# A change to a kernel

A Trainium2 kernel in Tile. Each change is traced through the code before it is run; then its result is given, and at the end why.

## The kernel

This version passes the check below. Parts that the changes do not touch are left out, as marked.

~~~python
from contextlib import ExitStack
from itertools import chain
import concourse.bass as bass
import concourse.tile as tile
from concourse import mybir
from concourse.masks import make_identity
from concourse._compat import with_exitstack
F32 = mybir.dt.float32
HALF = mybir.dt.float32r
I32 = mybir.dt.int32
AF = mybir.ActivationFunctionType
ALU = mybir.AluOpType
AX = mybir.AxisListType
PSUM = bass.MemoryType.PSUM
DRAM = bass.MemoryType.DRAM
P = 128
EPS = 1e-5
ROUND = 12582912.0
LOG2E = 1.4426950408889634
LN2_HI = 0.693359375
LN2_LO = -2.12194440e-4
TWO_OVER_PI = 0.6366197723675814
# ... lines 23 to 25 left out
N_MOD = 10
SHIFT_A, SCALE_A, GATE_A, SHIFT_F, SCALE_F, GATE_F, SCALE_C, SHIFT_C, GAMMA, BETA = range(N_MOD)
V_D, V_B1, V_B2, V_LNG, V_LNB, V_BQ, V_BK, V_BV, V_BP = 40, 44, 60, 64, 68, 72, 76, 80, 84
V_LRE, V_LIM, V_STEP = 88, 89, 90
N_VECS = 91
# ... lines 31 to 52 left out
):
    nc = tc.nc
    NB, L, D = x.shape
    KC = D // P
    CH = 512
    TT = CH // P
    NCH = L // CH
    FC = w1.shape[1] // P
    NH, HD = 16, 32
    NG = D // P
    NKT = L // P
    NQ = L // CH
    const = ctx.enter_context(tc.tile_pool(name="const", bufs=1))
    small = ctx.enter_context(tc.tile_pool(name="small", bufs=2))
    dpool = ctx.enter_context(tc.tile_pool(name="dpool", bufs=1, space=DRAM))
    vec = const.tile([P, N_VECS], F32, name="vec")
    nc.sync.dma_start(vec, vecs)
    cond = const.tile([P, KC, NB], F32, name="cond")
    nc.sync.dma_start(cond, condT.rearrange("(k p) b -> p k b", p=P))
    ident = const.tile([P, P], F32, name="ident")
    make_identity(nc, ident)
    mod = const.tile([P, N_MOD, KC, NB], F32, name="mod")
    u_scale = const.tile([P, KC, NB], F32, name="u_scale")
    z_scale = const.tile([P, KC, NB], F32, name="z_scale")
    z_shift = const.tile([P, KC, NB], F32, name="z_shift")
    gate_b2 = const.tile([P, KC, NB], F32, name="gate_b2")
    s_scale = const.tile([P, KC, NB], F32, name="s_scale")
    s_shift = const.tile([P, KC, NB], F32, name="s_shift")
    x2 = [dpool.tile([L, D], F32, name=f"x2_{b}") for b in range(NB)]
    kd = [dpool.tile([2, D, L], F32, name=f"kd_{b}") for b in range(NB)]
    qd = [dpool.tile([2, D, L], F32, name=f"qd_{b}") for b in range(NB)]
    vd = [dpool.tile([L, D], F32, name=f"vd_{b}") for b in range(NB)]
    od = [dpool.tile([D, L], F32, name=f"od_{b}") for b in range(NB)]
    sd = [dpool.tile([NH, L], F32, name=f"sd_{b}") for b in range(NB)]
    invd = [dpool.tile([NH, L], F32, name=f"invd_{b}") for b in range(NB)]
    def per_feature(at):
        return vec[:, at : at + KC].unsqueeze(2).to_broadcast([P, KC, NB])
    def rsqrt(v, y, n):
        nc.vector.tensor_scalar(
            y.bitcast(I32), v.bitcast(I32), -0.5, float(0x5F3759DF), ALU.mult, ALU.add
        )
        for _ in range(3):
            a = small.tile([P, n], F32, name="rs_a", tag=f"rs_a{n}")
            nc.vector.tensor_mul(a, y, y)
            b = small.tile([P, n], F32, name="rs_b", tag=f"rs_b{n}")
            nc.vector.tensor_mul(b, a, v)
            c = small.tile([P, n], F32, name="rs_c", tag=f"rs_c{n}")
            nc.vector.tensor_scalar(c, b, -0.5, 1.5, ALU.mult, ALU.add)
            nc.vector.tensor_mul(y, y, c)
    def ln_stats(src, n, mean, rstd):
        mv = small.tile([P, n, 2], F32, name="ln_mv", tag=f"ln_mv{n}")
        for t in range(n):
            st = small.tile([P, 6], F32, name="ln_st", tag="ln_st", bufs=4)
            nc.vector.bn_stats(st, src[:, t, :])
            nc.vector.bn_aggr(mv[:, t, :], st)
        v = small.tile([P, n], F32, name="ln_v", tag=f"ln_v{n}")
        nc.vector.tensor_scalar(v, mv[:, :, 1], EPS, None, ALU.add)
        nc.vector.tensor_copy(mean, mv[:, :, 0])
        rsqrt(v, rstd, n)
    def normalise(dst, src, mean, rstd, t):
        nc.vector.tensor_scalar(
            dst, src, mean[:, t : t + 1], rstd[:, t : t + 1], ALU.subtract, ALU.mult
        )
    def to_features(dst, xn, scale, shift, b, psum, tag):
        for k in range(KC):
            pt = psum.tile([P, CH], F32, name="pt_tf", tag=tag)
            for t in range(TT):
                nc.tensor.transpose(pt[:, t * P : (t + 1) * P], xn[:, t, k * P : (k + 1) * P], ident)
            nc.scalar.activation(
                dst[:, k, :], pt, AF.Identity,
                bias=shift[:, k, b : b + 1], scale=scale[:, k, b : b + 1],
            )
    def halves(hi, lo, psum, bias):
        nc.scalar.activation(hi, psum, AF.Identity, bias=bias, scale=1.0)
        nc.vector.scalar_tensor_tensor(lo, psum, bias, hi.bitcast(F32), ALU.add, ALU.subtract)
    def along_rows(dst, cols, psum, tag):
        pt = psum.tile([P, CH], F32, name="pt_ar", tag=tag)
        for k in range(KC):
            nc.tensor.matmul(
                pt[:, k * P : (k + 1) * P], cols[k].to_broadcast([P, P]), ident,
                start=True, stop=True,
            )
        nc.scalar.copy(dst, pt)
    with ExitStack() as one:
        xpool = one.enter_context(tc.tile_pool(name="xpool", bufs=3))
        xnp = one.enter_context(tc.tile_pool(name="xnp", bufs=1))
        wts = one.enter_context(tc.tile_pool(name="wts", bufs=1))
        s5c = one.enter_context(tc.tile_pool(name="s5c", bufs=1))
        gates = one.enter_context(tc.tile_pool(name="gates", bufs=1))
        feat = one.enter_context(tc.tile_pool(name="feat", bufs=1))
        s5w = one.enter_context(tc.tile_pool(name="s5w", bufs=1))
        work = one.enter_context(tc.tile_pool(name="work", bufs=2))
        ps = one.enter_context(tc.tile_pool(name="ps", bufs=2, space=PSUM))
        def load_x(b, c):
            xt = xpool.tile([P, TT, D], F32, name=f"x_{b}_{c}", tag="x")
            nc.sync.dma_start(xt, x[b, c * CH : (c + 1) * CH, :].rearrange("(t p) d -> p t d", p=P))
            return xt
# ... lines 150 to 152 left out
        for m, (src, at) in enumerate(sources):
            wm = feat.tile([P, KC, D], F32, name="wm", tag=("zT", "hT", "uT")[m % 3])
            nc.sync.dma_start(wm, src[:, at : at + D].rearrange("(k p) f -> p k f", p=P))
            pm = ps.tile([P, CH], F32, name="pm", tag="ps")
            for k in range(KC):
                nc.tensor.matmul(pm[:NB, :], cond[:, k, :], wm[:, k, :], start=k == 0, stop=k == KC - 1)
            row = s5w.tile([NB, D], F32, name="row", tag=f"m{m % 2}")
            nc.scalar.copy(row, pm[:NB, :])
            pr = ps.tile([P, CH], F32, name="pr", tag="ps")
# ... lines 162 to 169 left out
        tmp = small.tile([P, KC, NB], F32, name="zs")
# ... lines 171 to 178 left out
        def col(name):
            return s5c.tile([P, 1], F32, name=name)
        def ts(dst, a, s1, s2, op0, op1=None):
            if op1 is None:
                nc.vector.tensor_scalar(dst, a, s1, None, op0)
            else:
                nc.vector.tensor_scalar(dst, a, s1, s2, op0, op1)
        def stt(dst, a, s, b, op0, op1):
            nc.vector.scalar_tensor_tensor(dst, a, s, b, op0, op1)
        def poly(dst, r, cs):
            ts(dst, r, cs[-1], None, ALU.mult)
            for c in reversed(cs[1:-1]):
                stt(dst, dst, c, r, ALU.add, ALU.mult)
            ts(dst, dst, cs[0], None, ALU.add)
        def exp_full(dst, a, n):
            q, k, r = col(f"{n}q"), col(f"{n}k"), col(f"{n}r")
            ts(q, a, 88.0, -87.0, ALU.min, ALU.max)
            ts(k, q, LOG2E, ROUND, ALU.mult, ALU.add)
            ts(k, k, ROUND, None, ALU.subtract)
            stt(r, k, -LN2_HI, q, ALU.mult, ALU.add)
            stt(r, k, -LN2_LO, r, ALU.mult, ALU.add)
            poly(dst, r, [1.0, 1.0, 1 / 2, 1 / 6, 1 / 24, 1 / 120, 1 / 720, 1 / 5040])
            e = s5c.tile([P, 1], I32, name=f"{n}e")
            ts(e, k, 127.0, 8388608.0, ALU.add, ALU.mult)
            nc.vector.tensor_mul(dst, dst, e.bitcast(F32))
# ... lines 204 to 229 left out
        t_re = s5c.tile([P, CH], F32, name="t_re")
        t_im = s5c.tile([P, CH], F32, name="t_im")
# ... lines 232 to 241 left out
        while n < CH:
            ta = s5c.tile([P, CH // 2], F32, name="ta")
            tb = s5c.tile([P, CH // 2], F32, name="tb")
# ... lines 245 to 267 left out
        bT_re = s5c.tile([P, KC, P], F32, name="bT_re")
        bT_im = s5c.tile([P, KC, P], F32, name="bT_im")
        c2_re = s5c.tile([P, D], F32, name="c2_re")
        c2_im = s5c.tile([P, D], F32, name="c2_im")
        diag_d = s5c.tile([P, KC, P], F32, name="diag_d")
        br = s5w.tile([P, D], F32, name="br", tag="m2")
        bi = s5w.tile([P, D], F32, name="bi", tag="m3")
# ... lines 275 to 278 left out
        bb_re = s5w.tile([P, D], F32, name="bb_re", tag="m4")
        bb_im = s5w.tile([P, D], F32, name="bb_im", tag="m5")
# ... lines 281 to 284 left out
        for dst, src in ((bT_re, bb_re), (bT_im, bb_im)):
            pb = ps.tile([P, CH], F32, name="pb", tag="ps")
# ... lines 287 to 293 left out
        w1_sb = wts.tile([P, KC, FC * P], F32, name="w1_sb")
        w2_sb = wts.tile([P, FC, D], F32, name="w2_sb")
# ... lines 296 to 304 left out
        for name, src in (("wk", w_kT), ("wq", w_qT), ("wv", w_vT)):
            w = wts.tile([P, KC, D], F32, name=name)
# ... lines 307 to 309 left out
        bv_row = wts.tile([P, D], F32, name="bv_row")
        along_rows(bv_row, [vec[:, V_BV + k : V_BV + k + 1] for k in range(KC)], ps, "ps")
        bp_row = wts.tile([P, D], F32, name="bp_row")
        along_rows(bp_row, [vec[:, V_BP + k : V_BP + k + 1] for k in range(KC)], ps, "ps")
        gate = {}
        last = {}
        def batch_gates(b):
            made = []
            for name, cols in (("gate_a", mod[:, GATE_A]), ("gate_f", mod[:, GATE_F]), ("gb2", gate_b2)):
                g = gates.tile([P, D], F32, name=f"{name}_{b}", tag=name)
                along_rows(g, [cols[:, k, b : b + 1] for k in range(KC)], ps, "ps")
                made.append(g)
            gate[b] = made
        def state_space(b, c):
            xc = xt[b, c]
            mean = small.tile([P, TT], F32, name="mean")
            rstd = small.tile([P, TT], F32, name="rstd")
            ln_stats(xc, TT, mean, rstd)
            xn = xnp.tile([P, TT, D], F32, name="xn")
# ... lines 329 to 331 left out
            uT = feat.tile([P, KC, CH], F32, name="uT")
# ... lines 333 to 335 left out
            for w in (bT_re, bT_im):
                pu = ps.tile([P, CH], F32, name="pu", tag="ps")
# ... lines 338 to 340 left out
            m = [s5w.tile([P, CH], F32, name=f"m{i}") for i in range(6)]
# ... lines 342 to 352 left out
            h_re = s5w.tile([P, CH], F32, name="h_re")
            h_im = s5w.tile([P, CH], F32, name="h_im")
# ... lines 355 to 360 left out
            for i, h in enumerate((h_re, h_im)):
                keep = small.tile([P, 1], F32, name=f"last{i}")
                nc.vector.tensor_copy(keep, h[:, CH - 1 : CH])
                last[b, i] = keep
            yield
            for t in range(TT):
                cols = slice(t * P, (t + 1) * P)
                pa = ps.tile([P, CH], F32, name="pa", tag="ps")
                nc.tensor.matmul(pa, h_re[:, cols], c2_re, start=True, stop=False)
                nc.tensor.matmul(pa, h_im[:, cols], c2_im, start=False, stop=False)
                for k in range(KC):
                    nc.tensor.matmul(
                        pa[:, k * P : (k + 1) * P], uT[:, k, cols], diag_d[:, k, :],
                        start=False, stop=k == KC - 1,
                    )
                g = work.tile([P, D], F32, name="gated")
                nc.vector.tensor_mul(g, pa, gate[b][0])
                nc.gpsimd.tensor_tensor(xc[:, t, :], xc[:, t, :], g, ALU.add)
                if t % 2:
                    yield
        def feed_forward(b, c, beside):
            xc = xt[b, c]
            mean = small.tile([P, TT], F32, name="mean")
            rstd = small.tile([P, TT], F32, name="rstd")
            ln_stats(xc, TT, mean, rstd)
            xn = xnp.tile([P, TT, D], F32, name="xn")
            for t in range(TT):
                normalise(xn[:, t, :], xc[:, t, :], mean, rstd, t)
                nc.gpsimd.tensor_tensor(xc[:, t, :], xc[:, t, :], gate[b][2], ALU.add)
            zT = feat.tile([P, KC, CH], F32, name="zT")
            to_features(zT, xn, z_scale, z_shift, b, ps, "ps")
            po = ps.tile([P, TT, D], F32, name="po", bufs=1)
            def second(f, hid):
                for t in range(TT):
                    nc.tensor.matmul(
                        po[:, t, :], hid[:, t * P : (t + 1) * P], w2_sb[:, f, :],
                        start=f == 0, stop=f == FC - 1,
                    )
            before = None
            for f in range(FC):
                ph = ps.tile([P, CH], F32, name="ph")
                for k in range(KC):
                    nc.tensor.matmul(
                        ph, w1_sb[:, k, f * P : (f + 1) * P], zT[:, k, :], start=k == 0, stop=k == KC - 1
                    )
                hid = work.tile([P, CH], F32, name="hid", bufs=3)
                nc.scalar.activation(
                    hid, ph, AF.Gelu_apprx_tanh, bias=vec[:, V_B1 + f : V_B1 + f + 1], scale=1.0
                )
                if before is not None:
                    second(*before)
                before = (f, hid)
                next(beside, None)
            second(*before)
            for t in range(TT):
                g = work.tile([P, D], F32, name="gated")
                nc.vector.tensor_mul(g, po[:, t, :], gate[b][1])
                nc.gpsimd.tensor_tensor(xc[:, t, :], xc[:, t, :], g, ALU.add)
            for _ in beside:
                pass
        def attention_inputs(b, c):
            xc = xt.pop((b, c))
            at = slice(c * CH, (c + 1) * CH)
            mean = small.tile([P, TT], F32, name="mean")
            rstd = small.tile([P, TT], F32, name="rstd")
            ln_stats(xc, TT, mean, rstd)
            xn = xnp.tile([P, TT, D], F32, name="xn")
            for t in range(TT):
                normalise(xn[:, t, :], xc[:, t, :], mean, rstd, t)
                nc.gpsimd.tensor_tensor(xc[:, t, :], xc[:, t, :], bp_row, ALU.add)
            nc.sync.dma_start(x2[b][at, :].rearrange("(t p) d -> p t d", p=P), xc)
            yield
            hT = feat.tile([P, KC, CH], F32, name="hT")
            to_features(hT, xn, s_scale, s_shift, b, ps, "ps")
            yield
            for w, bias, dst in ((wk, V_BK, kd[b]), (wq, V_BQ, qd[b])):
                for g in range(KC):
                    pk = ps.tile([P, CH], F32, name="pk", tag="ps")
                    for k in range(KC):
                        nc.tensor.matmul(
                            pk, w[:, k, g * P : (g + 1) * P], hT[:, k, :], start=k == 0, stop=k == KC - 1
                        )
                    hi = work.tile([P, CH], HALF, name="hi")
                    lo = work.tile([P, CH], HALF, name="lo", bufs=1)
                    halves(hi, lo, pk, vec[:, bias + g : bias + g + 1])
                    nc.sync.dma_start(dst[0, g * P : (g + 1) * P, at], hi.bitcast(F32))
                    nc.sync.dma_start(dst[1, g * P : (g + 1) * P, at], lo.bitcast(F32))
                    yield
            for t in range(TT):
                pv = ps.tile([P, CH], F32, name="pv", tag="ps")
                for k in range(KC):
                    nc.tensor.matmul(
                        pv, hT[:, k, t * P : (t + 1) * P], wv[:, k, :], start=k == 0, stop=k == KC - 1
                    )
                vt = work.tile([P, D], F32, name="vt", tag="gated")
                nc.vector.tensor_add(vt, pv, bv_row)
                nc.sync.dma_start(vd[b][c * CH + t * P : c * CH + (t + 1) * P, :], vt)
                yield
        batch_gates(order[0][0])
        for _ in state_space(*order[0]):
            pass
        behind = iter(())
        for i, (b, c) in enumerate(order):
            ahead = iter(())
            if i + 1 < len(order):
                after = order[i + 1]
                xt[after] = load_x(*after)
                if after[0] not in gate:
                    batch_gates(after[0])
                ahead = state_space(*after)
            feed_forward(b, c, chain(behind, ahead))
            behind = attention_inputs(b, c)
        for _ in behind:
            pass
    NX = 10
    NY = NKT - NX
    YW = NY * P // 2
    with ExitStack() as two:
        fixed = two.enter_context(tc.tile_pool(name="fixed", bufs=1))
        kpool = two.enter_context(tc.tile_pool(name="kpool", bufs=4))
        qpool = two.enter_context(tc.tile_pool(name="qpool", bufs=4))
        ring = two.enter_context(tc.tile_pool(name="ring", bufs=21))
        ppool = two.enter_context(tc.tile_pool(name="ppool", bufs=3))
        rows = two.enter_context(tc.tile_pool(name="rows", bufs=2))
        work = two.enter_context(tc.tile_pool(name="work2", bufs=2))
        ps = two.enter_context(tc.tile_pool(name="ps2", bufs=1, space=PSUM))
        dsum = two.enter_context(tc.tile_pool(name="dsum", bufs=3, space=DRAM))
        ISQ = 1.0 / float(D) ** 0.5
        NPAIR = NH // 2
        blocks = [(b, p, c) for b in range(NB) for p in range(NPAIR) for c in range(NQ)]
        kst, qst, shifts, runs, tops = {}, {}, {}, {}, {}
        kept, probs, outs = {}, {}, {}
        wp = fixed.tile([P, KC, D], F32, name="wp")
        nc.sync.dma_start(wp, w_pT.rearrange("(k p) f -> p k f", p=P))
        nc.gpsimd.tensor_scalar(wp, wp, ISQ, None, ALU.mult)
        vst = [fixed.tile([P, NKT, 3, HD], F32, name=f"v{i}") for i in range(2)]
        for v in vst:
            nc.gpsimd.memset(v[:, :, 1, :], 1.0)
        def load_k(i):
            b, p, _ = blocks[NQ * i]
            for e in range(2):
                f = slice(HD * (2 * p + e), HD * (2 * p + e + 1))
                ks = kpool.tile([P, L], HALF, name="ks")
                for r in range(4):
                    nc.sync.dma_start(ks[32 * r : 32 * r + 32, :].bitcast(F32), kd[b][r % 2, f, :])
                kst[i, e] = ks
        def load_q(n):
            b, p, c = blocks[n]
            qs = qpool.tile([P, 2, CH], HALF, name="qs")
            for e in range(2):
                f = slice(HD * (2 * p + e), HD * (2 * p + e + 1))
                for i in range(4):
                    at = slice(32 * i, 32 * i + 32)
                    nc.sync.dma_start(qs[at, e, :].bitcast(F32), qd[b][i // 2, f, c * CH : (c + 1) * CH])
            qst[n] = qs
        def load_v(i):
            b, p, _ = blocks[NQ * i]
            for e in range(2):
                f = slice(HD * (2 * p + e), HD * (2 * p + e + 1))
                nc.sync.dma_start(vst[i % 2][:, :, 2 * e, :], vd[b][:, f].rearrange("(t p) d -> p t d", p=P))
        def raw_scores(n, kt):
            s = ps.tile([P, 2, CH], F32, name="s", bufs=2)
            for e in range(2):
                nc.tensor.matmul(
                    s[:, e, :], kst[n // NQ, e][:, kt * P : (kt + 1) * P], qst[n][:, e, :],
                    start=True, stop=True,
                )
            return s
        def keep(n, kt):
            s = raw_scores(n, kt)
            x = ring.tile([P, 2, CH], F32, name="x")
            nc.scalar.copy(x, s)
            kept[n, kt] = x
            if kt == 1:
                runs[n] = rows.tile([P, 2, CH], F32, name="run")
            if kt > 0:
                nc.vector.tensor_tensor(runs[n], s, kept[n, 0] if kt == 1 else runs[n], ALU.max)
        def across(n, e, t):
            if (e, t) == (0, 0):
                tops[n] = small.tile([P, 2 * TT, 2], F32, name="top", bufs=3)
            m = ps.tile([P, 2, CH], F32, name="m")
            for i in range(2):
                k = NX * P + i * YW
                nc.tensor.matmul(
                    m[:, i, :YW], qst[n][:, e, t * P : (t + 1) * P], kst[n // NQ, e][:, k : k + YW],
                    start=True, stop=True,
                )
            j = e * TT + t
            nc.vector.tensor_reduce(tops[n][:, j, 0:1], m[:, :, :YW], AX.XY, ALU.max, negate=True)
        def turn_run(n, e):
            pt = ps.tile([P, TT, P], F32, name="pt_run", tag="pt")
            for t in range(TT):
                nc.tensor.transpose(pt[:, t, :], runs[n][:, e, t * P : (t + 1) * P], ident)
            nc.vector.tensor_reduce(tops[n][:, e * TT : (e + 1) * TT, 1], pt, AX.X, ALU.max, negate=True)
            if e == 1:
                neg = small.tile([P, 2 * TT], F32, name="neg", bufs=3)
                nc.vector.tensor_reduce(neg, tops[n], AX.X, ALU.min)
                tops[n] = neg
                runs.pop(n)
        def spread(n):
            pt = ps.tile([P, CH], F32, name="pt_neg", tag="pt")
            nc.tensor.transpose(pt[: 2 * TT, :P], tops.pop(n), ident)
            row = small.tile([2 * TT, P], F32, name="neg_row")
            nc.scalar.copy(row, pt[: 2 * TT, :P])
            flat = dsum.tile([1, 2 * CH], F32, name="flat")
            nc.sync.dma_start(flat.rearrange("o (t p) -> (o t) p", p=P), row)
            shift = rows.tile([P, 2, CH], F32, name="shift")
            nc.sync.dma_start(shift.rearrange("p e q -> p (e q)"), flat.to_broadcast([P, 2 * CH]))
            shifts[n] = shift
        def take_off(n, kt):
            x = kept[n, kt]
            nc.gpsimd.tensor_tensor(x, x, shifts[n], ALU.add)
        def make(n, kt):
            s = raw_scores(n, kt)
            x = ppool.tile([P, 2, CH], F32, name="pT")
            nc.vector.tensor_tensor(x, s, shifts[n], ALU.add)
            kept[n, kt] = x
        def exponentials(n, kt):
            x = kept.pop((n, kt))
            nc.scalar.activation(x, x, AF.Exp)
            probs[n, kt] = x
        def weighted(n, kt, first, final):
            if first:
                outs[n] = ps.tile([P, CH], F32, name="o")
            x = probs.pop((n, kt))
            v = vst[(n // NQ) % 2]
            for e in range(2):
                nc.tensor.matmul(
                    outs[n][64 * e : 64 * e + 64, :], v[:, kt, e : e + 2, :], x[:, e, :],
                    start=first, stop=final,
                )
            if final:
                b, p, c = blocks[n]
                raw = work.tile([P, CH], F32, name="raw")
                nc.scalar.copy(raw, outs.pop(n))
                cols = slice(c * CH, (c + 1) * CH)
                for e in range(2):
                    j = 2 * p + e
                    nc.sync.dma_start(od[b][HD * j : HD * j + HD, cols], raw[96 * e : 96 * e + 32, :])
                    nc.sync.dma_start(sd[b][j : j + 1, cols], raw[32 + 32 * e : 33 + 32 * e, :])
        held, ending = {}, {}
        def last_rows(b):
            g_row = rows.tile([P, D], F32, name="g_row", bufs=1)
            along_rows(g_row, [s_scale[:, k, b : b + 1] for k in range(KC)], ps, "pt")
            t_row = rows.tile([P, D], F32, name="t_row", bufs=1)
            along_rows(t_row, [s_shift[:, k, b : b + 1] for k in range(KC)], ps, "pt")
            ending[b] = g_row, t_row
        def fetch_sums(b, c):
            sm = small.tile([P, 64], F32, name="sm")
            nc.sync.dma_start(sm, sd[b][:, c * CH : (c + 1) * CH].rearrange("h (s i) -> h s i", i=64))
            held[b, c, "sm"] = sm
        def invert(b, c):
            sm = held.pop((b, c, "sm"))
            nc.vector.reciprocal(sm, sm)
            nc.sync.dma_start(invd[b][:, c * CH : (c + 1) * CH].rearrange("h (s i) -> h s i", i=64), sm)
        def fetch(b, qt):
            at = slice(qt * P, (qt + 1) * P)
            o4 = work.tile([P, NG, P], F32, name="o4")
            nc.sync.dma_start(o4, od[b][:, at].rearrange("(g r) q -> r g q", r=P))
            by = work.tile([P, NG, P], F32, name="by")
            heads = invd[b][:, at].rearrange("(g j) q -> j g q", j=4)
            for j in range(4):
                nc.sync.dma_start(
                    by[32 * j : 32 * j + 32, :, :], heads[j : j + 1, :, :].to_broadcast([32, NG, P])
                )
            xr = work.tile([P, D], F32, name="xr")
            nc.sync.dma_start(xr, x2[b][at, :])
            nc.gpsimd.tensor_tensor(o4, o4, by, ALU.mult)
            held[b, qt] = o4, xr
        def project(b, qt):
            o4, h = held[b, qt]
            if b == NB - 1:
                py = ps.tile([P, 2, CH], F32, name="py2", tag="m")[:, 0, :]
            else:
                py = ps.tile([P, CH], F32, name="py", tag="pt")
            for g in range(NG):
                nc.tensor.matmul(py, o4[:, g, :], wp[:, g, :], start=g == 0, stop=g == NG - 1)
            nc.vector.tensor_add(h, py, h)
            st = small.tile([P, 6], F32, name="st3")
            nc.vector.bn_stats(st, h)
            mv = small.tile([P, 2], F32, name="mv3", bufs=3)
            nc.vector.bn_aggr(mv, st)
            held[b, qt] = h, mv
        def deviation(b, qt):
            h, mv = held[b, qt]
            w = ps.tile([P, 3], F32, name="dev", tag="pt")
            v, c = w[:, 0:1], w[:, 1:2]
            half = small.tile([P, 1], F32, name="half3")
            y = small.tile([P, 1], F32, name="scale3", bufs=3)
            nc.vector.tensor_scalar(v, mv[:, 1:2], EPS, None, ALU.add)
            nc.vector.tensor_scalar(half, v, -0.5, None, ALU.mult)
            nc.vector.tensor_scalar(
                y.bitcast(I32), v.bitcast(I32), -0.5, float(0x5F3759DF), ALU.mult, ALU.add
            )
            for _ in range(3):
                nc.vector.tensor_scalar(c, y, y, half, ALU.mult, ALU.mult)
                nc.vector.scalar_tensor_tensor(y, c, 1.5, y, ALU.add, ALU.mult)
            shift = small.tile([P, 1], F32, name="shift3", bufs=3)
            nc.vector.tensor_scalar(c, mv[:, 0:1], y, None, ALU.mult)
            nc.vector.tensor_scalar(shift, c, -1.0, None, ALU.mult)
            held[b, qt] = h, y, shift
        def last_norm(b, qt):
            h, scale, shift = held.pop((b, qt))
            g_row, t_row = ending[b]
            z = ps.tile([P, CH], F32, name="z", tag="pt")
            nc.scalar.activation(z, h, AF.Identity, bias=shift, scale=scale)
            y = work.tile([P, D], F32, name="y", tag="by")
            nc.vector.tensor_tensor(y, z, g_row, ALU.mult)
            nc.gpsimd.tensor_tensor(h, h, t_row, ALU.add)
            nc.gpsimd.tensor_tensor(y, y, h, ALU.add)
            nc.sync.dma_start(out[b, qt * P : (qt + 1) * P, :], y)
        AHEAD = 15
        NP = 8
        twice = (3, 7)
        keeps, m = [], 0
        for i in range(NP):
            w = 2 if i in twice else 1
            keeps.append(list(range(m, m + w)))
            m += w
        uses, kx, ky = [], 0, NX
        for i in range(NP):
            if (i + AHEAD) % NP in twice:
                uses.append([kx, kx + 1])
                kx += 2
            else:
                uses.append([kx, ky])
                kx += 1
                ky += 1
        assert m == NX and kx == NX and ky == NKT
        due = {}
        def after(j, what, *args):
            due.setdefault(j, []).append((what, args))
        N = len(blocks)
        FIRST = -AHEAD - 8
        for i in range(N // NQ):
            after(max(FIRST, NP * NQ * i - AHEAD - 12), load_k, i)
            after(max(FIRST + 3, NP * NQ * i - 9), load_v, i)
        for n in range(N):
            after(max(FIRST + 1 + n, NP * n - AHEAD - 6), load_q, n)
            after(NP * n - AHEAD + NP + 1, turn_run, n, 0)
            after(NP * n - AHEAD + NP + 3, turn_run, n, 1)
            after(NP * n - AHEAD + NP + 4, spread, n)
        for b in range(NB):
            for c in range(NQ):
                n = (b * NPAIR + NPAIR - 1) * NQ + c
                j = NP * (n + 1) + 3
                after(j, fetch_sums, b, c)
                after(j + 2, invert, b, c)
                if b == NB - 1:
                    j, gap = j + 4, 2
                else:
                    j, gap = NP * (NPAIR * NQ * (b + 1) + 2 + 4 * c), 7
                if c == 0:
                    after(j, last_rows, b)
                for t in range(TT):
                    qt = c * TT + t
                    after(j + gap * t, fetch, b, qt)
                    after(j + gap * t + 3, project, b, qt)
                    after(j + gap * t + 4, deviation, b, qt)
                    after(j + gap * t + 5, last_norm, b, qt)
        with tc.manual_schedule():
            def run_due(j):
                for what, args in due.pop(j, ()):
                    what(*args)
            def block_at(j):
                n, i = divmod(j, NP)
                return (n, i) if 0 <= n < N else (None, i)
            for j in range(FIRST, NP * N + 2):
                run_due(j)
                n, i = block_at(j + AHEAD)
                todo = list(keeps[i]) if n is not None else []
                now, k = block_at(j)
                if now is not None and uses[k][1] >= NX:
                    make(now, uses[k][1])
                if n is not None:
                    across(n, i // TT, i % TT)
                if now is not None:
                    exponentials(now, uses[k][0])
                for kt in todo:
                    keep(n, kt)
                if now is not None:
                    exponentials(now, uses[k][1])
                n, i = block_at(j + 1)
                if n is not None:
                    for kt in uses[i]:
                        if kt < NX:
                            take_off(n, kt)
                n, i = block_at(j - 1)
                if n is not None:
                    for h, kt in enumerate(uses[i]):
                        weighted(n, kt, i == 0 and h == 0, i == NP - 1 and h == 1)
            for j in sorted(due):
                run_due(j)
def kernel(**inputs):
# ... lines 755 to 758 left out
    z, o = "L0_cond_", "L1_cond_"
    def cols(v):
        return v.reshape(-1, P).T
    wqkv = a[o + "Wqkv"].reshape(16, 32, 3, 512)
    bqkv = a[o + "bqkv"].reshape(16, 32, 3)
    vecs = np.concatenate(
        [cols(a[z + "bm"]), cols(a[z + "bc"]), cols(a[o + "bg"]), cols(a[o + "bb"]),
         cols(a[z + "D_diag"]), cols(a[z + "b1"]), cols(a[z + "b2"]),
         cols(a[o + "ln_g"]), cols(a[o + "ln_b"])]
        + [cols(bqkv[:, :, i].reshape(512)) for i in range(3)]
        + [cols(a[o + "bp"]), cols(a[z + "Lam_re"]), cols(a[z + "Lam_im"]), cols(a[z + "log_step"])],
        axis=1,
    )
# ... lines 772 to 792 left out
    args = [
        nc.dram_tensor(k, v.shape, mybir.dt.from_np(v.dtype), kind="ExternalInput").ap()
        for k, v in feeds.items()
    ]
    args.append(nc.dram_tensor("out_0", a["x"].shape, F32, kind="ExternalOutput").ap())
    with tile.TileContext(nc) as tc:
        tile_s5_block_then_sln_attention(tc, *args)
    return run_bass_kernel_spmd(nc, [feeds], core_ids=[0]).results[0]["out_0"]
~~~

## The check

Each version is built for the chip and then run in the instruction-level simulator with its race detector on. The run must end, and the outputs must be finite and agree with the reference within bounds. A version can fail by a data race, a semaphore race, a deadlock, NaN or inf, wrong values, a read of memory that it has not written, or a refusal by the build. The simulator fills memory that was never written with NaN and refuses most reads of bytes that still belong to an earlier tile. Tile gives a tile its slot at its first write; tiles of one tag take their slots in the order in which the code first writes them, while other ready work may be reordered; a deadlock over slots is found when the kernel is built.

## Change 1, to the kernel above

~~~diff
--- before.py
+++ after.py
@@ -480,7 +480,7 @@
         kpool = two.enter_context(tc.tile_pool(name="kpool", bufs=4))
         qpool = two.enter_context(tc.tile_pool(name="qpool", bufs=4))
         ring = two.enter_context(tc.tile_pool(name="ring", bufs=21))
-        ppool = two.enter_context(tc.tile_pool(name="ppool", bufs=3))
+        ppool = two.enter_context(tc.tile_pool(name="ppool", bufs=2))
         rows = two.enter_context(tc.tile_pool(name="rows", bufs=2))
         work = two.enter_context(tc.tile_pool(name="work2", bufs=2))
         ps = two.enter_context(tc.tile_pool(name="ps2", bufs=1, space=PSUM))
@@ -488,8 +488,17 @@
         ISQ = 1.0 / float(D) ** 0.5
         NPAIR = NH // 2
         blocks = [(b, p, c) for b in range(NB) for p in range(NPAIR) for c in range(NQ)]
+        u, v = NPAIR - 2, NPAIR - 1
+        blocks[-2 * NQ :] = [(NB - 1, p, c) for p, c in (
+            (u, 0), (u, 1), (u, 2), (v, 0), (v, 1), (v, 2), (u, 3), (v, 3))]
+        pairs, opens = [], []
+        for n, (b, p, _) in enumerate(blocks):
+            if (b, p) not in pairs:
+                pairs.append((b, p))
+                opens.append(n)
+        pair_of = [pairs.index((b, p)) for b, p, _ in blocks]
         kst, qst, shifts, runs, tops = {}, {}, {}, {}, {}
-        kept, probs, outs = {}, {}, {}
+        kept, probs, outs, ends = {}, {}, {}, {}
         wp = fixed.tile([P, KC, D], F32, name="wp")
         nc.sync.dma_start(wp, w_pT.rearrange("(k p) f -> p k f", p=P))
         nc.gpsimd.tensor_scalar(wp, wp, ISQ, None, ALU.mult)
@@ -497,7 +506,7 @@
         for v in vst:
             nc.gpsimd.memset(v[:, :, 1, :], 1.0)
         def load_k(i):
-            b, p, _ = blocks[NQ * i]
+            b, p = pairs[i]
             for e in range(2):
                 f = slice(HD * (2 * p + e), HD * (2 * p + e + 1))
                 ks = kpool.tile([P, L], HALF, name="ks")
@@ -514,7 +523,7 @@
                     nc.sync.dma_start(qs[at, e, :].bitcast(F32), qd[b][i // 2, f, c * CH : (c + 1) * CH])
             qst[n] = qs
         def load_v(i):
-            b, p, _ = blocks[NQ * i]
+            b, p = pairs[i]
             for e in range(2):
                 f = slice(HD * (2 * p + e), HD * (2 * p + e + 1))
                 nc.sync.dma_start(vst[i % 2][:, :, 2 * e, :], vd[b][:, f].rearrange("(t p) d -> p t d", p=P))
@@ -522,7 +531,7 @@
             s = ps.tile([P, 2, CH], F32, name="s", bufs=2)
             for e in range(2):
                 nc.tensor.matmul(
-                    s[:, e, :], kst[n // NQ, e][:, kt * P : (kt + 1) * P], qst[n][:, e, :],
+                    s[:, e, :], kst[pair_of[n], e][:, kt * P : (kt + 1) * P], qst[n][:, e, :],
                     start=True, stop=True,
                 )
             return s
@@ -542,7 +551,7 @@
             for i in range(2):
                 k = NX * P + i * YW
                 nc.tensor.matmul(
-                    m[:, i, :YW], qst[n][:, e, t * P : (t + 1) * P], kst[n // NQ, e][:, k : k + YW],
+                    m[:, i, :YW], qst[n][:, e, t * P : (t + 1) * P], kst[pair_of[n], e][:, k : k + YW],
                     start=True, stop=True,
                 )
             j = e * TT + t
@@ -583,7 +592,7 @@
             if first:
                 outs[n] = ps.tile([P, CH], F32, name="o")
             x = probs.pop((n, kt))
-            v = vst[(n // NQ) % 2]
+            v = vst[pair_of[n] % 2]
             for e in range(2):
                 nc.tensor.matmul(
                     outs[n][64 * e : 64 * e + 64, :], v[:, kt, e : e + 2, :], x[:, e, :],
@@ -596,8 +605,14 @@
                 cols = slice(c * CH, (c + 1) * CH)
                 for e in range(2):
                     j = 2 * p + e
-                    nc.sync.dma_start(od[b][HD * j : HD * j + HD, cols], raw[96 * e : 96 * e + 32, :])
                     nc.sync.dma_start(sd[b][j : j + 1, cols], raw[32 + 32 * e : 33 + 32 * e, :])
+                for e in range(2):
+                    j = 2 * p + e
+                    if n == len(blocks) - 1:
+                        dst = ends["o"][1][64 + HD * e : 64 + HD * e + HD, 1, :]
+                    else:
+                        dst = od[b][HD * j : HD * j + HD, cols]
+                    nc.sync.dma_start(dst, raw[96 * e : 96 * e + 32, :])
         held, ending = {}, {}
         def last_rows(b):
             g_row = rows.tile([P, D], F32, name="g_row", bufs=1)
@@ -605,14 +620,16 @@
             t_row = rows.tile([P, D], F32, name="t_row", bufs=1)
             along_rows(t_row, [s_shift[:, k, b : b + 1] for k in range(KC)], ps, "pt")
             ending[b] = g_row, t_row
-        def fetch_sums(b, c):
+        def fetch_sums(b, c, heads=slice(0, NH), width=64):
+            src = sd[b][heads, c * CH : (c + 1) * CH].rearrange("h (s i) -> h s i", i=width)
             sm = small.tile([P, 64], F32, name="sm")
-            nc.sync.dma_start(sm, sd[b][:, c * CH : (c + 1) * CH].rearrange("h (s i) -> h s i", i=64))
-            held[b, c, "sm"] = sm
-        def invert(b, c):
+            rows_used = src.shape[0] * src.shape[1]
+            nc.sync.dma_start(sm[:rows_used, :width], src)
+            held[b, c, "sm"] = sm[:rows_used, :width]
+        def invert(b, c, heads=slice(0, NH), width=64):
             sm = held.pop((b, c, "sm"))
             nc.vector.reciprocal(sm, sm)
-            nc.sync.dma_start(invd[b][:, c * CH : (c + 1) * CH].rearrange("h (s i) -> h s i", i=64), sm)
+            nc.sync.dma_start(invd[b][heads, c * CH : (c + 1) * CH].rearrange("h (s i) -> h s i", i=width), sm)
         def fetch(b, qt):
             at = slice(qt * P, (qt + 1) * P)
             o4 = work.tile([P, NG, P], F32, name="o4")
@@ -623,24 +640,33 @@
                 nc.sync.dma_start(
                     by[32 * j : 32 * j + 32, :, :], heads[j : j + 1, :, :].to_broadcast([32, NG, P])
                 )
-            xr = work.tile([P, D], F32, name="xr")
+            xr = work.tile([P, D], F32, name="xr", bufs=3)
             nc.sync.dma_start(xr, x2[b][at, :])
+            held[b, qt] = o4, by, xr
+        def divide(b, qt):
+            o4, by, xr = held[b, qt]
             nc.gpsimd.tensor_tensor(o4, o4, by, ALU.mult)
             held[b, qt] = o4, xr
-        def project(b, qt):
-            o4, h = held[b, qt]
-            if b == NB - 1:
+        def project(b, qt, groups=tuple(range(NG))):
+            o4, h, *py = held[b, qt]
+            if py:
+                py = py[0]
+            elif len(groups) == NG:
                 py = ps.tile([P, 2, CH], F32, name="py2", tag="m")[:, 0, :]
             else:
                 py = ps.tile([P, CH], F32, name="py", tag="pt")
-            for g in range(NG):
+            for g in groups:
                 nc.tensor.matmul(py, o4[:, g, :], wp[:, g, :], start=g == 0, stop=g == NG - 1)
+            held[b, qt] = o4, h, py
+            if groups[-1] == NG - 1:
+                held[b, qt] = h, moments(h, py)
+        def moments(h, py):
             nc.vector.tensor_add(h, py, h)
             st = small.tile([P, 6], F32, name="st3")
             nc.vector.bn_stats(st, h)
-            mv = small.tile([P, 2], F32, name="mv3", bufs=3)
+            mv = small.tile([P, 2], F32, name="mv3", bufs=4)
             nc.vector.bn_aggr(mv, st)
-            held[b, qt] = h, mv
+            return mv
         def deviation(b, qt):
             h, mv = held[b, qt]
             w = ps.tile([P, 3], F32, name="dev", tag="pt")
@@ -660,15 +686,84 @@
             nc.vector.tensor_scalar(shift, c, -1.0, None, ALU.mult)
             held[b, qt] = h, y, shift
         def last_norm(b, qt):
-            h, scale, shift = held.pop((b, qt))
-            g_row, t_row = ending[b]
+            h, scale, shift = held[b, qt]
             z = ps.tile([P, CH], F32, name="z", tag="pt")
             nc.scalar.activation(z, h, AF.Identity, bias=shift, scale=scale)
-            y = work.tile([P, D], F32, name="y", tag="by")
-            nc.vector.tensor_tensor(y, z, g_row, ALU.mult)
-            nc.gpsimd.tensor_tensor(h, h, t_row, ALU.add)
+            y = work.tile([P, D], F32, name="y")
+            nc.vector.tensor_tensor(y, z, ending[b][0], ALU.mult)
+            held[b, qt] = h, y
+        def close(b, qt):
+            h, y = held.pop((b, qt))
+            nc.gpsimd.tensor_tensor(h, h, ending[b][1], ALU.add)
             nc.gpsimd.tensor_tensor(y, y, h, ALU.add)
             nc.sync.dma_start(out[b, qt * P : (qt + 1) * P, :], y)
+        LB, LC = NB - 1, NQ - 1
+        def spare(name):
+            return ring.tile([P, 2, CH], F32, name=name, tag="x")
+        def end_fetch():
+            cols = slice(LC * CH, (LC + 1) * CH)
+            ends["o"] = [spare("o01"), spare("o23")]
+            ends["by"] = [spare("by01"), spare("by23")]
+            ends["h"] = [spare("h01"), spare("h23")]
+            for g in range(NG):
+                r = P if g < NG - 1 else P // 2
+                nc.sync.dma_start(ends["o"][g // 2][:r, g % 2, :], od[LB][g * P : g * P + r, cols])
+                end_divisors(range(4 * g, 4 * g + r // HD))
+            for t in range(TT):
+                at = slice((LC * TT + t) * P, (LC * TT + t + 1) * P)
+                nc.sync.dma_start(ends["h"][t // 2][:, t % 2, :], x2[LB][at, :])
+        def end_divisors(heads):
+            cols = slice(LC * CH, (LC + 1) * CH)
+            for j in heads:
+                at = slice(HD * (j % 4), HD * (j % 4) + HD)
+                nc.sync.dma_start(
+                    ends["by"][j // 8][at, j // 4 % 2, :], invd[LB][j : j + 1, cols].to_broadcast([HD, CH])
+                )
+        def end_divide(g):
+            at = slice(0, P) if g < NG - 1 else slice(0, P // 2)
+            o, by = ends["o"][g // 2][at, g % 2, :], ends["by"][g // 2][at, g % 2, :]
+            nc.gpsimd.tensor_tensor(o, o, by, ALU.mult)
+        def end_project(groups):
+            if "py" not in ends:
+                ends["py"] = [ps.tile([P, 2, CH], F32, name="py4", tag="s", bufs=2) for _ in range(2)]
+            for t in range(TT):
+                for g in groups:
+                    nc.tensor.matmul(
+                        ends["py"][t // 2][:, t % 2, :], ends["o"][g // 2][:, g % 2, t * P : (t + 1) * P],
+                        wp[:, g, :], start=g == 0, stop=g == NG - 1,
+                    )
+        def end_last():
+            late = slice(NH - 2, NH)
+            fetch_sums(LB, LC, late, 16)
+            invert(LB, LC, late, 16)
+            end_divisors(range(NH - 2, NH))
+            at = slice(P // 2, P)
+            o, by = ends["o"][1][at, 1, :], ends["by"][1][at, 1, :]
+            nc.vector.tensor_tensor(o, o, by, ALU.mult)
+            end_project([NG - 1])
+            g_row, t_row = ending[LB]
+            mv = small.tile([P, TT, 2], F32, name="mv4")
+            for t in range(TT):
+                h, py = ends["h"][t // 2][:, t % 2, :], ends["py"][t // 2][:, t % 2, :]
+                nc.vector.tensor_add(h, py, h)
+                st = small.tile([P, 6], F32, name="st3")
+                nc.vector.bn_stats(st, h)
+                nc.vector.bn_aggr(mv[:, t, :], st)
+            v = small.tile([P, TT], F32, name="v4")
+            scale = small.tile([P, TT], F32, name="scale4")
+            shift = small.tile([P, TT], F32, name="shift4")
+            nc.vector.tensor_scalar(v, mv[:, :, 1], EPS, None, ALU.add)
+            rsqrt(v, scale, TT)
+            nc.vector.scalar_tensor_tensor(shift, mv[:, :, 0], -1.0, scale, ALU.mult, ALU.mult)
+            for t in range(TT):
+                qt = LC * TT + t
+                h = ends["h"][t // 2][:, t % 2, :]
+                y = ends["o"][t // 2][:, t % 2, :]
+                nc.scalar.activation(y, h, AF.Identity, bias=shift[:, t : t + 1], scale=scale[:, t : t + 1])
+                nc.gpsimd.tensor_tensor(h, h, t_row, ALU.add)
+                nc.vector.tensor_tensor(y, y, g_row, ALU.mult)
+                nc.vector.tensor_tensor(y, y, h, ALU.add)
+                nc.sync.dma_start(out[LB, qt * P : (qt + 1) * P, :], y)
         AHEAD = 15
         NP = 8
         twice = (3, 7)
@@ -692,9 +787,10 @@
             due.setdefault(j, []).append((what, args))
         N = len(blocks)
         FIRST = -AHEAD - 8
-        for i in range(N // NQ):
-            after(max(FIRST, NP * NQ * i - AHEAD - 12), load_k, i)
-            after(max(FIRST + 3, NP * NQ * i - 9), load_v, i)
+        for i, n in enumerate(opens):
+            free = NP * (max(m for m in range(N) if pair_of[m] == i - 2) + 1) if i > 1 else FIRST
+            after(max(free, NP * n - AHEAD - 12), load_k, i)
+            after(max(FIRST + 3, NP * n - 9), load_v, i)
         for n in range(N):
             after(max(FIRST + 1 + n, NP * n - AHEAD - 6), load_q, n)
             after(NP * n - AHEAD + NP + 1, turn_run, n, 0)
@@ -702,22 +798,37 @@
             after(NP * n - AHEAD + NP + 4, spread, n)
         for b in range(NB):
             for c in range(NQ):
-                n = (b * NPAIR + NPAIR - 1) * NQ + c
-                j = NP * (n + 1) + 3
+                j = NP * (blocks.index((b, NPAIR - 1, c)) + 1) + 1
+                if (b, c) == (LB, LC):
+                    most = slice(0, NH - 2)
+                    j = NP * (N - 1) - 2
+                    after(j - 3, fetch_sums, b, c, most)
+                    after(j - 1, invert, b, c, most)
+                    after(j + 1, end_fetch)
+                    for g in range(NG):
+                        after(j + 5 + g, end_divide, g)
+                    after(NP * N + 2, end_project, list(range(NG - 1)))
+                    after(NP * N + 20, end_last)
+                    continue
                 after(j, fetch_sums, b, c)
                 after(j + 2, invert, b, c)
-                if b == NB - 1:
-                    j, gap = j + 4, 2
-                else:
-                    j, gap = NP * (NPAIR * NQ * (b + 1) + 2 + 4 * c), 7
                 if c == 0:
-                    after(j, last_rows, b)
+                    after(j + 2, last_rows, b) if b == LB else after(NP * (NPAIR * NQ * (b + 1) + 2), last_rows, b)
                 for t in range(TT):
                     qt = c * TT + t
-                    after(j + gap * t, fetch, b, qt)
-                    after(j + gap * t + 3, project, b, qt)
-                    after(j + gap * t + 4, deviation, b, qt)
-                    after(j + gap * t + 5, last_norm, b, qt)
+                    if b == LB:
+                        k = j + 3 + 2 * t
+                        after(k + 3, project, b, qt)
+                    else:
+                        k = NP * (NPAIR * NQ * (b + 1) + 2 + 3 * qt // 2) + 3
+                        for g in range(NG):
+                            after(k + 3 + g, project, b, qt, (g,))
+                    last = k + 3 if b == LB else k + 6
+                    after(k, fetch, b, qt)
+                    after(k + 2, divide, b, qt)
+                    after(last + 1, deviation, b, qt)
+                    after(last + 2, last_norm, b, qt)
+                    after(last + 3, close, b, qt)
         with tc.manual_schedule():
             def run_due(j):
                 for what, args in due.pop(j, ()):
~~~

### Trace

1. The hunks, in order.
   - `ppool` goes from bufs 3 to 2 (4096 B per slot).
   - The last `2 * NQ` entries of `blocks` are reordered. `pairs` replaces `blocks[NQ * i]` in `load_k` and `load_v`, and `pair_of` replaces `n // NQ` in `raw_scores`, `across` and `weighted`.
   - `weighted` stores the sums first, and for the last block writes `ends["o"][1]` instead of `od`.
   - `fetch_sums` and `invert` take `heads` and `width`.
   - `fetch` is split from `divide`, and `xr` gets bufs 3.
   - `project` takes `groups`; `mv3` gets bufs 4.
   - `last_norm` is split from `close`, and `y` leaves tag `by`.
   - New `spare`, `end_fetch`, `end_divisors`, `end_divide`, `end_project` and `end_last` use ring tag `x` and PSUM tag `s`.
   - The steps for loads and endings are rescheduled.

2. Sizes. D = 512 follows from the (16, 32, 3, 512) reshape. `uses` asserts ky == NKT: six single steps after NX = 10 give NKT = 16, so L = 2048, NQ = 4, NPAIR = 8, KC = NG = 4. NB is not printed; NB = 2 is used for the numbers, so N = 64. The findings below, the SBUF total of step 3 apart, depend only on offsets from N.

3. SBUF in phase two, bytes per partition.
   - wp 8192, v 12288, ks 32768, qs 16384, ring 86016, pT 8192.
   - rows: run and shift 16384, g_row and t_row 4096.
   - work2: raw 4096, o4 4096, by 4096, xr 6144, y 4096.
   - Together 206848. `const` is 1440 and `small`, padded to 32 B, about 3296, from the printed tiles.
   - Total 211584 against about 208 KiB. It fits by about 1,200 B on the printed tiles; left-out lines might hold other small ones.

4. PSUM: `s` 2 × 2 banks, `m` 2, `pt` 1, `o` 1, eight in all. `py4` uses tag `s` with the same shape and bufs, so nothing is added.

5. Do the K loads still find a slot? Pairs 13, 14 and 15 open at blocks 52, 56 and 59. For i = 15 the last block of pair 13 is 55, so free = 8·56 = 448, and max(448, 472 − 27 = 445) = 448. Pair 13's last `make` is at j = 447. The first reader of pair 15 is block 59 at j = 472 − 15 = 457. For i = 14, 448 − 27 = 421 against free 416. Four slots hold two pairs at each point. This is sound.

6. V loads: i = 15 at 472 − 9 = 463 writes `vst[1]`, last read for pair 13 at j = 448. Pair 14 stays in `vst[0]`, and `weighted` picks by `pair_of[n] % 2`. Block 62 (pair 14) and block 63 (pair 15) thus read different tiles. No overwrite occurs.

7. Does two-deep `ppool` lock? One pT is made per step at most, exponentiated in that step and consumed by `weighted` in the next. `make` at j+1 comes before that consumption in code order, so two are live. The third, at j+2, comes after the first's last reader. Two slots suffice.

8. Does the group-wise `project` for b < LB keep `pt` open across another user of the single `pt` slot? k ≡ 3 mod 8, so the groups run at residues 6, 7, 0 and 1. `turn_run` is at residues 2 and 4, `spread` at 5, deviation at 2 and last_norm at 3. `last_rows` is at residue 0, but in the 16 steps before the first group. Precedence gives `3 * qt // 2` whole blocks, so the residues hold. No `pt` tile is asked for between groups. Closed.

9. Ring room at `end_fetch`. Its step is j = 8·63 − 2 + 1 = 503. Block 63's ten `keep` tiles were written at 489 to 496. Block 62 has only kt 8 and 9 left. Twelve plus six spares is 18 of 21. Even by rotation, the sixth spare needs block 62's fifth tile, already consumed. No lock.

10. The late shapes: heads 14 and 15 at width 16 give 2·32 = 64 rows of 16, matching `sm[:64, :16]`; the first fetch gives 14·8 = 112 rows of 64. `end_last` works on partitions 64 to 127 with both SBUF inputs starting at 64, the same quadrant, so the Trainium skill's hazard of inputs in different quadrants does not arise. The six `ends` tiles are written through slices; `o23` partitions 64 to 127 of slot 1 are written by `weighted` of block 63 at j = 512, before `end_last`.

11. Now the contents read by the early fetch. Who writes `sd[LB]` for heads 0 to 13 and columns of c = 3? Only the `final` branch of `weighted`. Heads 12 and 13 belong to u = 6, and (u, 3) is the second-to-last entry, block 62. The final call needs `block_at(j - 1)` = (62, 7), that is j − 1 = 503, so j = 504.

12. When is it read? `j = NP * (N - 1) - 2` is 502. `after(j - 3, fetch_sums, b, c, most)` runs at 499, `invert` at 501, `end_fetch` at 503. At 499 block 62 is only in its fourth step. No earlier `weighted` writes heads 12 and 13 in columns 1536 to 2047: blocks 56 to 58 cover c = 0 to 2 of u. `sd` is a bufs=1 DRAM tile of its own, with no other writer.

13. Could the tracked dependencies repair this? The load is traced before the store, so the later store is ordered after the read, not the reverse. Reordering within Tile would preserve that order, and `manual_schedule` follows the code. The load therefore takes two heads of never-written DRAM on every schedule, which the simulator holds as NaN: `sm` rows 96 to 111.

14. Follow it. `nc.vector.reciprocal(sm, sm)` at 501 turns NaN into NaN, and `invd` receives it. `end_fetch` at 503 also reads `od[LB]` rows 384 to 447 in the same columns, likewise stored only at 504. `end_divide(3)` multiplies these, and `end_project([3])` sums them over K into every output column of the last 512 rows. `end_last` re-fetches only heads 14 and 15, so nothing replaces heads 12 and 13.

15. Compare the other chunks for the formula: `NP * (blocks.index(...) + 1) + 1` gives, for (v, 2) at block 61, 8·62 + 1 = 497, after its final store at 496. Its u head was stored at block 58. Only the last chunk is early, by five steps for the sums and one for `od`.

16. Weighing: capacity, slots, K/V lifetimes and the PSUM slot close. The certain fault is the early read of `sd` and `od` for heads 12 and 13. It raises no ordering conflict, since the accesses are ordered, only the wrong way round. Because the simulator supplies NaN for unwritten bytes, it is expected to surface as NaN at the DMA or reciprocal and in the final rows. Being labelled as an unwritten read is the nearest alternative.

Verdict before the run: it produces NaN or inf (chance of passing: 4 in 100).

### Result

The version produced NaN or inf.

~~~text
NonfiniteError: sd_1_90 has 1024 nan elements, 14.285714285714285%
~~~

## Trying a fix

Steps 11 to 14 found this. `sd_1_90` is `sd` for b = 1; 1024 of 7168 elements are heads 12 and 13 among the 14 × 512 fetched at 499. All three reads must follow step 504, with `end_divide` still before `end_project` at 514.

~~~diff
--- before.py
+++ after.py
@@ -802,10 +802,10 @@
                 if (b, c) == (LB, LC):
                     most = slice(0, NH - 2)
-                    j = NP * (N - 1) - 2
+                    j = NP * (N - 1) + 4
                     after(j - 3, fetch_sums, b, c, most)
                     after(j - 1, invert, b, c, most)
                     after(j + 1, end_fetch)
                     for g in range(NG):
-                        after(j + 5 + g, end_divide, g)
+                        after(j + 2 + g, end_divide, g)
                     after(NP * N + 2, end_project, list(range(NG - 1)))
                     after(NP * N + 20, end_last)
~~~

With `j` at 508 the sums are fetched at 505, inverted at 507, and `end_fetch` runs at 509, after block 62's stores at 504 and before block 63 needs `ends["o"]` at 512. The divides fall at 510 to 513, before the projection at 514. No tile is added, and by 509 the ring holds fewer live tiles. The remaining risk is a fault in the later, not yet simulated `end_last`. Chance of passing: 90 in 100.

The patched version passed the check.

The patched version passed, so the new steps 505, 507, 509 and 510 to 513 hold together and no second fault showed, in `end_last` or elsewhere; it was not run on a chip. The patch cures the fault. The sums load and `end_fetch` start six steps later, also for heads that were stored in time. Reading heads 12 and 13 apart, after 504, would mend it too. "All three reads must follow" holds for those two heads only.

## Why change 1 failed

The deciding rule is that a load traced ahead of a store keeps that place: dependencies follow code order. The schedule in the code gives the order of the two, and the checker's NaN fill makes the early read show.

Before the change, `blocks` ran in pair order and `j = NP * (n + 1) + 3` put every chunk's sums load three steps after the final `weighted` of its last pair.

A chip would be harmed too (not run): nothing refills heads 12 and 13, so the program divides by whatever DRAM held, and the last 512 rows come out wrong.

The trace in hindsight. Steps 11 to 13 decided it, and they hold: store at 504, load at 499, and no dependency that could turn them round.

The message settles the place left open in step 16: it fires on the source of the sums load, ahead of the reciprocal. It also confirms the guess of NB - 1 = 1 in step 2. The failing version was built and run, so the SBUF sum of step 3, which covered printed tiles only, hid no overflow.

The second early read, of `od` at 503, is gone from the patched version as well, which takes those rows at 509.

To carry over. When work units are reordered and a read of their DRAM results is pulled forward, compute for every head and chunk in the read's slice the step of its last store and compare it with the step of the load. Dependency tracking follows code order and will not move a load behind a store written later.
